# A change to a kernel

A Trainium2 kernel in raw Bass for eight cores. Each change is traced through the code before it is run; then its result is given, and at the end why.

## The inputs

From the reference program:

~~~python
kernel_name = 'mk_vit_tower_d2_tok_img768_r4_a6e4ff'
~~~

The reference program's inputs, by name, type and shape, before any split over the cores:

~~~text
x: float32 [32, 3, 96, 96]
L0_tok_W: float32 [192, 3, 16, 16]
L0_tok_b: float32 [192]
L0_attn_w_qkv: float32 [192, 576]
L0_attn_tab_vk: float32 [30, 16]
L0_attn_tab_hk: float32 [30, 16]
L0_attn_tab_vv: float32 [30, 16]
L0_attn_tab_hv: float32 [30, 16]
L0_attn_w_proj: float32 [192, 192]
L0_attn_b_proj: float32 [192]
L0_ffn_P: float32 [8, 192, 16]
L0_ffn_C: float32 [8, 64, 16]
L0_ffn_W1: float32 [8, 64, 16, 32]
L0_ffn_b1: float32 [8, 64, 32]
L0_ffn_W2: float32 [8, 64, 32, 16]
L0_ffn_b2: float32 [8, 64, 16]
L0_ffn_G1: float32 [128, 64]
L0_ffn_g1b: float32 [64]
L0_ffn_G2: float32 [64, 192]
L0_ffn_g2b: float32 [192]
L1_attn_norm_scale: float32 [192]
L1_attn_norm_bias: float32 [192]
L1_attn_W_attn: float32 [192, 576]
L1_attn_b_attn: float32 [576]
L1_attn_W_proj: float32 [192, 192]
L1_attn_b_proj: float32 [192]
L1_attn_sinks: float32 [12]
L1_attn_rezero: float32 [1]
L1_ffn_w_in: float32 [1024, 192]
L1_ffn_g_in: float32 [192]
L1_ffn_w_out: float32 [192, 512]
L1_ffn_g_out: float32 [512]
~~~

## The kernel

This version passes the check below. Parts that the changes do not touch are left out, as marked.

~~~python
import concourse.bass as bass
from concourse import mybir
from contextlib import ExitStack
F32, BF16 = mybir.dt.float32, mybir.dt.bfloat16
ACT, ALU, AX = mybir.ActivationFunctionType, mybir.AluOpType, mybir.AxisListType
CORES = 8
ALL_IMAGES, SIDE, PATCH = 32, 96, 16
IMAGES = ALL_IMAGES // CORES
GRID = SIDE // PATCH
TOK = GRID * GRID
NT = IMAGES * TOK
PER = 2
GROUPS = IMAGES // PER
GT = PER * TOK
E = 192
EC = E // 2
HEADS, HD = 12, 16
HP = 32
HG = HEADS // 4
QW = 64
NTW = (IMAGES - 1) * TOK + QW
PK = 3 * PATCH * PATCH // 128
ROWS, COLS = 7, 5
S_, R_, M_, H_, TOPK, G_ = 8, 16, 64, 32, 4, 64
CH = M_ * H_ // 128
UNITS = S_ * CH
HU = UNITS // 2
HELD = 48
W1_COLS = M_ * H_ + S_ * M_ * H_ // (S_ * R_)
FF = 512
LN_EPS, RMS_EPS, Q_EPS = 1e-5, 1e-6, 1e-5
NEG, TAKEN, SENTINEL = -1e30, -1e38, -3e38
ROUND = 1.5 * 2.0 ** 23
# ... lines 34 to 37 left out
MAIN, QUAD = 128, 32
LEFT = NT - MAIN
HALVES = 2
# ... lines 41 to 47 stand in the diff
    shape[axis] = n
    return ap.to_broadcast(shape)
def group(p):
    return slice(p * GT, (p + 1) * GT)
# ... lines 52 to 60 left out
KEY_SLOTS = ROWS + 1
class LayerNorm:
    def __init__(self, nc, tag, sem, sb, ps, banks, ident, eps, src, xnT, scale=None, bias=None):
        self.eps = eps
        self.nc, self.ps, self.banks, self.ident, self.src, self.xnT = nc, ps, banks, ident, src, xnT
        self.scale, self.bias = scale, bias
# ... lines 67 to 131 left out
class Attention:
    GROUP_COLS = 128
    TURNED = ((4, 5), (7, 6))
    SUMS = ((0, 1), (2, 3))
    def __init__(self, nc, tag, sem, sb, ps, ident, QT, KT, va, UT, start, rows, sinks=None):
        self.nc, self.ps, self.ident, self.QT, self.KT, self.va, self.UT = nc, ps, ident, QT, KT, va, UT
        self.start, self.sinks = start, sinks
        self.keys = TOK if sinks is None else TOK + 1
        self.probs = [sb(f"{tag}_probs{p}", [128, HEADS * QW]) for p in range(GROUPS)]
        self.pt = [sb(f"{tag}_probs_by_key{p}", [128, HEADS // 2, 128]) for p in range(GROUPS)]
        self.top, self.den = sb(f"{tag}_row_max", [128, GROUPS, HEADS]), sb(f"{tag}_row_sum", [128, GROUPS, HEADS])
# ... lines 143 to 148 stand in the diff
        self.turned_copied = [sem(f"{tag}_turned_copied{p}") for p in range(GROUPS)]
        self.sums_copied = [sem(f"{tag}_sums_copied{p}") for p in range(GROUPS)] if sinks is None else None
        self.n = 0
    def gpsimd(self, pool):
        for p in range(GROUPS):
            self.nc.gpsimd.memset(self.probs[p][:, :].rearrange("q (h x) -> q h x", x=QW)[:, :, self.keys:QW],
# ... lines 155 to 169 stand in the diff
            for bb in range(PER):
                at = g * NT + (p * PER + bb) * TOK
# ... lines 172 to 177 left out
    def turn(self, pe, p):
        pe.wait_ge(self.cleared, GROUPS)
        pe.wait_ge(self.exp_ready, p + 1)
        for n in range(HEADS // 2):
            pair = self.probs[p][:, n * 128:(n + 1) * 128]
            out = self.ps[:, self.TURNED[p][n // 4], n % 4 * 128:(n % 4 + 1) * 128]
            last = self.nc.tensor.transpose(out, pair, self.ident[:, :])
            if n == 3:
                last.then_inc(self.turned, 1)
        last.then_inc(self.turned, 1)
    def weighted_sums(self, pe, p):
        pe.wait_ge(self.shifted, GROUPS)
        pe.wait_ge(self.turned_copied[p], 2)
        for g in range(HG):
            for bb in range(PER):
                for j in range(4):
                    row, jj, quad = QW * (j % 2), j // 2, HP * out_quadrant(j)
                    at = g * GT + bb * TOK
                    out = self.ps[quad:quad + HP, self.SUMS[p][j % 2], at:at + TOK]
                    last = self.nc.tensor.matmul(out, self.va[row:row + TOK, p * PER + bb, 2 * g + jj, :],
                                                 self.pt[p][row:row + TOK, 2 * g + jj, QW * bb:QW * bb + TOK],
                                                 start=True, stop=True)
        last.then_inc(self.summed, 1)
    def spread_shares(self, pe, p, out):
        pe.wait_ge(self.share_ready, p + 1)
        queries = self.ident[:, :].rearrange("q (b x) -> q b x", x=QW)[:, :, 0:TOK]
        for g in range(HG):
            last = self.nc.tensor.matmul(images(out(g)), self.share[:, p, g, :, :].rearrange("q j d -> q (j d)"), queries,
                                         start=True, stop=True)
        last.then_inc(self.spread_done, 1)
    def by_head(self, ap):
        return ap.rearrange("q (j g) -> q j g", j=4)
    def scores_of(self, p):
        cols = p * self.GROUP_COLS
        return self.ps[:, 0:4, cols:cols + HG * self.keys].rearrange("q j (g k) -> q j g k", g=HG)
    def probs_of(self, p):
        return self.probs[p][:, :].rearrange("q (g j x) -> q j g x", j=4, g=HG)
    def shift(self, dve, p):
        nc, top = self.nc, self.top[:, p, :]
        dve.wait_ge(self.scored, GROUPS)
        nc.vector.reduce_max(self.by_head(top), self.scores_of(p), AX.X).then_inc(self.steps, 1)
        self.n += 1
        dve.wait_ge(self.steps, self.n)
        nc.vector.tensor_tensor(self.probs_of(p)[:, :, :, 0:self.keys], self.scores_of(p),
                                spread(self.by_head(top), 3, self.keys), ALU.subtract).then_inc(self.shifted, 1)
    def scalar_exp(self, act, p):
        act.wait_ge(self.shifted, p + 1)
        part = self.probs[p][:, :].rearrange("q (h x) -> q h x", x=QW)[:, :, 0:self.keys]
        self.nc.scalar.activation(part, part, ACT.Exp).then_inc(self.exp_ready, 1)
    def sum_up(self, dve, p):
        dve.wait_ge(self.exp_ready, p + 1)
        self.nc.vector.reduce_sum(self.by_head(self.den[:, p, :]), self.probs_of(p)[:, :, :, 0:self.keys], AX.X).then_inc(
            self.steps, 1)
        self.n += 1
        dve.wait_ge(self.steps, self.n)
        self.nc.vector.reciprocal(self.inverse[:, p, :].rearrange("q (g odd jj) -> q g jj odd", g=HG, odd=2),
                                  self.den[:, p, :].rearrange("q (jj odd g) -> q g jj odd", g=HG, odd=2)).then_inc(
            self.steps, 1)
        self.n += 1
        dve.wait_ge(self.steps, self.n)
        if self.sinks is not None:
            dve.wait_ge(self.cleared, GROUPS + 1)
        self.nc.vector.tensor_copy(self.share[:, p, :, :, 0:HD].rearrange("q g j d -> q (g j) d"),
                                   spread(self.inverse[:, p, :], 2, HD)).then_inc(self.share_ready, 1)
    def copy_turned(self, eng, copy, p, half):
        eng.wait_ge(self.turned, 2 * p + half + 1)
        first, last = 4 * half, (4, HEADS // 2)[half]
        copy(self.pt[p][:, first:last, :].rearrange("k n q -> k (n q)"),
             self.ps[:, self.TURNED[p][half], 0:(last - first) * 128]).then_inc(self.turned_copied[p], 1)
    def copy_sums(self, eng, copy, p, half):
        eng.wait_ge(self.summed, p + 1)
        rows = slice(64 * half, 64 * (half + 1))
        copy(self.UT[rows, :, group(p)], self.ps[rows, self.SUMS[p][half], 0:HG * GT].rearrange(
            "f (g q) -> f g q", g=HG)).then_inc(self.sums_copied[p], 1)
# ... lines 252 to 272 left out
X_LOADS = [(0, 1), (1, 2), (2, 4), (4, PK)]
EARLY_PACKS = ("w1", "qkv0", "places0", "keys0", "sums0")
def program(nc, ins, shapes, ins_types, out):
    with ExitStack() as ctx:
        def sem(name):
            return ctx.enter_context(nc.semaphore(name))
        def allocator(stack):
            return lambda name, shape, dt=F32: stack.enter_context(nc.sbuf_tensor(name, shape, dt))
        sb, opening, closing = allocator(ctx), ExitStack(), ExitStack()
        early, late = allocator(opening), allocator(closing)
        ps = ctx.enter_context(nc.psum_tensor("banks", [128, 8, 512], F32))
        held, tiles, loaded = {}, {}, {}
# ... lines 285 to 306 left out
        def await_pack(eng, pack):
            eng.wait_ge(loaded[pack], 16 * len(tiles[pack]))
# ... lines 309 to 311 left out
        ident = held["ident"]
        h0, h1, h2, h3 = (sb(f"h{k}", [GT, GROUPS, E]) for k in range(4))
        hb0, hb1, hb2 = (sb(f"h{k}_and_bias", [GT, GROUPS, E]) for k in range(3))
# ... lines 315 to 327 stand in the diff
        zT, z_rest = sb("zT", [128, MAIN + QUAD]), sb("z_rest", [128, NT])
# ... lines 329 to 336 left out
        marked_ready, e_exp, weighed = sem("scores_marked_ready"), sem("expert_exp_ready"), sem("experts_weighed")
        best_centred, best_exp_ready = sem("best_centred"), sem("best_exp_ready")
        share_steps, e_shared = sem("share_steps"), sem("expert_exp_shared")
        wt_turned, w_totalled = sem("weights_turned"), sem("w_totalled")
        wt_copied = [sem(f"weights_copied{h}") for h in range(HALVES)]
# ... lines 342 to 352 left out
        xnT0 = early("xnT0", [EC, 2, NTW])
# ... lines 354 to 360 stand in the diff
        q0_classed, q0_ready = sem("q0_classed"), sem("q0_ready")
        q0_by_column, q0_halved = sem("q0_by_column"), sem("q0_halved")
        o0_classed, o0_ready, out0_done = sem("o0_classed"), sem("o0_ready"), sem("out0_product")
        h1_ready, h2_ready, h3_ready = sem("h1_ready"), sem("h2_ready"), sem("h3_ready")
# ... lines 365 to 367 left out
        attn0 = Attention(nc, "a0", sem, early, ps, ident, QT0, KT0, va0, UT0, None, HD)
        opening.close()
        ctx.enter_context(closing)
        W = M_ + TOPK
        sc, marked = late("expert_scores", [128, HALVES, VH, W]), late("scores_marked", [128, HALVES, VH, W])
        best, wanted = late("best", [128, HALVES, VH, 8]), late("wanted", [128, HALVES, VH, 8])
        ex, best_exp = late("expert_exp", [128, HALVES, VH, M_]), late("best_exp", [128, HALVES, VH, TOPK])
        total = late("exp_total", [128, HALVES, VH])
        xnT2 = late("xnT2_and_ones", [EC + 1, 2, NTW])
# ... lines 377 to 386 stand in the diff
        q1_ready, k1_parts, k1_folded, k1_ready, v1_ready = (sem("q1_ready"), sem("k1_parts"), sem("k1_folded"),
                                                             sem("k1_ready"), sem("v1_ready"))
# ... lines 389 to 412 left out
        def head_columns(bank, rows=128):
            return ps[0:rows, bank, 0:HG * NT]
# ... lines 415 to 430 left out
        def weights_of(i):
# ... lines 432 to 439 stand in the diff
            n = len(heads) * NT
# ... lines 441 to 449 stand in the diff
        HALF = HH * M_
# ... lines 451 to 457 stand in the diff
            lo, hi = X_LOADS[k]
            eng.dma_start(emb[:, lo:hi, :], ins["emb"][:, lo:hi, :]).then_inc(emb_loaded[k], 16)
        with nc.Block() as block:
# ... lines 461 to 487 left out
            def _(pe):
# ... lines 489 to 514 left out
                for bank, w, done in ((4, "wq0", q0_done), (5, "wk0", k0_done)):
                    wide = held[w].shape[3]
                    for g in range(HG):
                        for a in range(2):
                            for first_row in range(0, 128, wide):
                                last = nc.tensor.matmul(ps[first_row:first_row + wide, bank, g * NT:(g + 1) * NT],
# ... lines 521 to 539 stand in the diff
                cols, to = position_classes(base[:, :]), [position_classes(head_columns(bank)) for bank in (6, 7)]
# ... lines 541 to 551 left out
                pe.wait_ge(q0_ready, 1)
# ... lines 553 to 576 stand in the diff
                                                stop=g == HG - 1)
                    last.then_inc(done, 1)
                stay_warm(2, 5)
                for p in range(GROUPS):
                    pe.wait_ge(o0_ready, p + 1)
                    project_out(p, held["wp0"], OT0, out0_done)
                await_pack(pe, "choice")
# ... lines 584 to 601 left out
                    last.then_inc(e_scored, 1)
# ... lines 603 to 616 stand in the diff
                    for qq in range(0, S_ // 2, 2):
# ... lines 618 to 631 left out
                def first(i):
                    if i == 1:
                        pe.wait_ge(z_copied, 2)
                    if i >= 3:
                        pe.wait_ge(mult_done, i - 2)
                    to, _ = by_bank(i)
                    for n, u in enumerate(sextet(i)):
                        half, c, j = unit(u)
                        s = HH * half + j
                        last = nc.tensor.matmul(to[:, n // 3, n % 3 * NT:(n % 3 + 1) * NT],
                                                w_stack[:, s, c * 128:(c + 1) * 128], z_stack[:, s, :], start=True,
                                                stop=True)
                    last.then_inc(h_done, 1)
                def second(k):
# ... lines 646 to 652 stand in the diff
                                             wt[0:M_, 2 * HH * half + j, :], start=half == 0, stop=False,
                                             skip_group_check=True)
                    pe.wait_ge(mult_done, (4 * k + 3) // 6 + 1)
                    for u in range(4 * k, 4 * k + 4):
                        j = unit(u)[2]
                        last = nc.tensor.matmul(to[HP * j:HP * j + R_, :], held["W2"][:, u * R_:(u + 1) * R_],
# ... lines 659 to 669 stand in the diff
                for i in range(SEXTETS):
# ... lines 671 to 674 left out
                    if i == TURN_AT + 1:
                        pe.wait_ge(wt_copied[1], 1)
# ... lines 677 to 685 stand in the diff
                pe.wait_ge(comb_ready, 1)
# ... lines 687 to 690 left out
                pe.wait_ge(gated_ready, 1)
# ... lines 692 to 731 stand in the diff
                for p in range(GROUPS):
                    pe.wait_ge(x_quantised, p + 1)
                    for a in range(2):
# ... lines 735 to 741 stand in the diff
                        for a in range(2):
# ... lines 743 to 750 left out
                for p in range(GROUPS):
                    pe.wait_ge(y_quantised, p + 1)
                    for a in range(4):
                        last = nc.tensor.transpose(bank_bf16(128, 2 + p, 4 * GT)[:, a * GT:(a + 1) * GT],
# ... lines 755 to 760 stand in the diff
                    last.then_inc(down_done, 1)
            @block.scalar
            def _(act):
# ... lines 764 to 773 left out
                nc.scalar.mul(base[:, :], head_columns(4), HD ** -0.5).then_inc(base_ready, 1)
# ... lines 775 to 796 stand in the diff
                    norm1.scalar(act, p)
# ... lines 798 to 813 left out
                for i in range(SEXTETS):
# ... lines 815 to 820 left out
                    if i == TURN_AT + 3:
                        act.wait_ge(wt_turned, 2)
                        copy_weights(nc.scalar.copy, 1, range(HH - 1), range(2))
# ... lines 824 to 838 stand in the diff
                preload(ACT.Sqrt, 2)
                await_pack(act, "attention1")
# ... lines 841 to 854 stand in the diff
                preload(ACT.Sqrt, 4)
                for p in range(GROUPS):
                    act.wait_ge(f_measured, 2 * p + 2)
# ... lines 858 to 863 stand in the diff
                def silu(p):
# ... lines 865 to 886 left out
            def _(dve):
# ... lines 888 to 901 left out
                for p in range(GROUPS):
                    dve.wait_ge(q0_halved, p + 1)
                    nc.vector.tensor_tensor(q_of_group(QT0[:, :], p), q_of_group(QT0[:, :], p),
                                            q_of_group(head_columns(6), p), ALU.add).then_inc(q0_ready, 1)
                attn0.shift(dve, 0)
# ... lines 907 to 920 stand in the diff
                    nc.vector.tensor_tensor(h1[:, p, :], ps[0:GT, 1 + p, 0:E], hb0[:, p, :], ALU.add).then_inc(h1_ready, 1)
# ... lines 922 to 950 left out
                def shares(h):
                    dve.wait_ge(best_exp_ready, h + 1)
                    nc.vector.reduce_sum(total[:, h, :], best_exp[:, h, :, :], AX.X).then_inc(share_steps, 1)
                    dve.wait_ge(share_steps, 2 * h + 1)
                    nc.vector.reciprocal(total[:, h, :], total[:, h, :]).then_inc(share_steps, 1)
# ... lines 956 to 963 stand in the diff
# ... lines 964 to 966 left out
# ... lines 967 to 994 stand in the diff
# ... lines 995 to 1035 left out
                def shared_out(p):
                    dve.wait_ge(attn1.summed, p + 1)
                    dve.wait_ge(share1_ready, p + 1)
                    for half in range(2):
                        rows = slice(64 * half, 64 * (half + 1))
# ... lines 1041 to 1052 stand in the diff
                    attended_again(p)
# ... lines 1054 to 1077 left out
                dve.wait_ge(f_rooted, GROUPS)
# ... lines 1079 to 1085 stand in the diff
                    dve.wait_ge(silu_ready, p + 1)
# ... lines 1087 to 1107 left out
                for p in range(GROUPS):
                    dve.wait_ge(down_done, p + 1)
                    nc.vector.scalar_tensor_tensor(res[:, p, :], ps[0:GT, p, 0:E], y_dq[:, p:p + 1], h3[:, p, :],
                                                   ALU.mult, ALU.add).then_inc(res_ready, 1)
            @block.gpsimd
# ... lines 1113 to 1119 stand in the diff
                    nc.gpsimd.tensor_tensor(dst[:, :, :], src[:, :, :], spread(bias, 1, GROUPS), ALU.add).then_inc(
# ... lines 1121 to 1163 left out
                attn1.gpsimd(pool)
# ... lines 1165 to 1178 stand in the diff
                nc.gpsimd.tensor_tensor(yg[:, 0, :], y[:, 0, :], held["gb_out"][0:GT, :], ALU.mult).then_inc(y0_gained, 1)
def laid_out(x, x_own, np, bf16):
# ... lines 1181 to 1185 left out
    tok_w = a["L0_tok_W"].reshape(E, PK, 128).transpose(1, 2, 0)
# ... lines 1187 to 1193 stand in the diff
        return w.reshape(2, EC, -1).transpose(1, 0, 2)
# ... lines 1195 to 1236 left out
    keys, halves = classes(a["L0_attn_tab_vk"], a["L0_attn_tab_hk"], False), z(2, 64, KEY_SLOTS, 4, HP)
# ... lines 1238 to 1264 left out
        for odd in range(2):
# ... lines 1266 to 1331 left out
    for core in range(CORES):
# ... lines 1333 to 1343 left out
~~~

## The check

Each version is built for the chip and then run in the instruction-level simulator with its race detector on. The run must end, and the outputs must be finite and agree with the reference within bounds. A version can fail by a data race, a semaphore race, a deadlock, NaN or inf, wrong values, a read of memory that it has not written, or a refusal by the build. The simulator fills memory that was never written with NaN and refuses most reads of bytes that still belong to an earlier tile.

## Change 1, to the kernel above

~~~diff
--- before.py
+++ after.py
@@ -41,7 +41,7 @@
 HH = S_ // HALVES
 VH = HH + 1
 W1_CHUNKS = 4
-W_CHUNKS, W_CHUNK, W_FROM, W_AT, TURN_AT = 4, 512, 6, 18, 4
+W_PIECES, W_WITH, W_AT, TURN_AT = ((0, 0, 1024), (0, 1024, 2048), (1, 0, 768)), (3, 4, 6), 9, 4
 def spread(ap, axis, n):
     ap = ap.unsqueeze(axis)
     shape = list(ap.shape)
@@ -143,6 +143,7 @@
         self.inverse = sb(f"{tag}_sums_inverse", [128, GROUPS, HEADS])
         self.share, self.share_ready = sb(f"{tag}_share", [128, GROUPS, HG, 4, rows]), sem(f"{tag}_share")
         self.spread_done = sem(f"{tag}_shares_spread")
+        self.masked, self.sunk = (sem(f"{tag}_masked"), sem(f"{tag}_sinks_set")) if sinks is not None else (None, None)
         self.cleared, self.scored, self.shifted = sem(f"{tag}_cleared"), sem(f"{tag}_scored"), sem(f"{tag}_shifted")
         self.steps, self.exp_ready = sem(f"{tag}_softmax_steps"), sem(f"{tag}_exp")
         self.turned, self.summed = sem(f"{tag}_turned"), sem(f"{tag}_summed")
@@ -155,15 +156,18 @@
                                   0.0).then_inc(self.cleared, 1)
         if self.sinks is not None:
             self.nc.gpsimd.memset(self.share[:, :, :, :, HD:], 0.0).then_inc(self.cleared, 1)
-    def start_scores(self, pe):
-        ident, mask, ones = self.start
+    def mask(self, pe):
+        ident, mask = self.start
         for j in range(4):
             to = self.ps[:, j, 0:GROUPS * self.GROUP_COLS].rearrange("q (p x) -> q p x", p=GROUPS)
-            self.nc.tensor.matmul(to[:, :, 0:HG * self.keys], ident, spread(mask, 1, GROUPS), start=True, stop=False,
-                                  skip_group_check=True)
-            self.nc.tensor.matmul(to[:, :, TOK:HG * self.keys:self.keys], ones,
-                                  spread(self.sinks[0:1, j * HG:(j + 1) * HG], 1, GROUPS), start=False, stop=False,
-                                  skip_group_check=True)
+            last = self.nc.tensor.matmul(to[:, :, 0:HG * self.keys], ident, spread(mask, 1, GROUPS), start=True,
+                                         stop=False, skip_group_check=True)
+        last.then_inc(self.masked, 1)
+    def set_sinks(self, act):
+        act.wait_ge(self.masked, 1)
+        sinks = self.sinks[:, :].rearrange("q (j g) -> q j g", j=4)
+        for p in range(GROUPS):
+            self.nc.scalar.copy(self.scores_of(p)[:, :, :, TOK], sinks).then_inc(self.sunk, 1)
     def scores(self, pe, p):
         cols = p * self.GROUP_COLS
         for g in range(HG):
@@ -315,13 +319,14 @@
         biases_added = sem("biases_added")
         scaled_bias, scaled_bias_ready = sb("bp1_times_rezero", [GT, E]), sem("bp1_times_rezero_ready")
         w_q = [sb("w_in_rounded", [EC, 2, 2 * FF], BF16), sb("w_out_rounded", [128, 4, E], BF16)]
-        w_sums, all_ones = sb("w_sums", [128, 2, W_CHUNKS]), sb("all_ones", [128, 128])
-        w_total, w_step, w_inv = sb("w_totals", [128, 2]), sb("w_steps", [128, 2]), sb("w_inverse", [128, 2])
+        w_sums, all_ones = sb("w_sums", [128, len(W_PIECES)]), sb("all_ones", [128, 128])
+        w_step, w_inv = sb("w_steps", [128, 2]), sb("w_inverse", [128, 2])
         w_unit = sb("w_units", [128, 2])
         sums_cleared, w_measured = sem("w_sums_cleared"), sem("w_measured")
-        w_scaled, w_rounded = sem("w_scaled"), sem("w_rounded")
+        w_scaled, w_clipped, w_rounded = sem("w_scaled"), sem("w_clipped"), sem("w_rounded")
         zeros, zeros_ready = sb("zeros", [128, 512], BF16), sem("zeros_ready")
         act_junk = sb("act_junk", [1, 9])
+        w_twice = sb("weights_twice", [128, HALVES, VH, 2, M_])
         w_stack = sb("w1_parts_by_row", [STACK, S_, M_ * H_], BF16)
         w1_cut, w1_stacked = sem("w1_cut"), sem("w1_parts_stacked")
         xnT1 = sb("xnT1", [EC, 2, NT])
@@ -354,7 +359,7 @@
         base, QT0, KT0 = early("q0_scaled", [128, HG * NT]), early("QT0", [128, HG * NT]), early("KT0", [128, HG * NT])
         va0, va0_started = early("va0", [128, IMAGES, HEADS // 2, HP]), sem("va0_started")
         UT0, OT0 = early("UT0", [128, HG, NT]), early("OT0", [HEADS // HG * HD, HG, NT])
-        share0, share0_ready = early("share0", [HEADS // HG * HD, HG, NT]), sem("share0_ready")
+        share0, share0_ready = early("share0", [HEADS // HG * HD, GROUPS, HG * GT]), sem("share0_ready")
         pads0, pads1 = sem("pads0_cleared"), sem("pads1_cleared")
         q0_done, k0_done, v0_done = sem("q0_product"), sem("k0_product"), sem("v0_product")
         base_ready, k0_ready, v0_ready = sem("q0_scaled"), sem("k0_ready"), sem("v0_ready")
@@ -377,10 +382,10 @@
         QT1, KT1 = late("QT1", [128, HG * NT]), late("KT1", [128, HG * NT])
         k1_roped = late("k1_roped_parts", [128, HG * NT])
         va1 = late("va1", [128, IMAGES, HEADS // 2, HP])
-        norm2 = LayerNorm(nc, "ln2", sem, late, ps, (3, 4), ident, held["eps"][0:GT, 0:1], h2, xnT2[:, :, 0:NT], held["norm_scale"],
+        norm2 = LayerNorm(nc, "ln2", sem, late, ps, (5, 6), ident, held["eps"][0:GT, 0:1], h2, xnT2[:, :, 0:NT], held["norm_scale"],
                           held["norm_bias"])
         attn1 = Attention(nc, "a1", sem, late, ps, ident, QT1, KT1, va1, None,
-                          (held["identb"][:, :], held["mask1"][:, :], all_ones[0:1, :]), HP, held["sinks"])
+                          (held["identb"][:, :], held["mask1"][:, :]), HP, held["sinks"])
         hiding = ExitStack()
         hidden = allocator(hiding)("hidden", [128, HELD * NT])
         q1_done, k1_done, v1_done = sem("q1_product"), sem("k1_product"), sem("v1_product")
@@ -432,8 +437,10 @@
             half, _, j = unit(6 * i)
             at = half * 2 * HH + (HH if unit(sextet(i)[-1])[0] != half else j)
             return wt[:, at:at + len(sextet(i)), :]
+        def place_of_turned(h, j):
+            return ((6, j * NT), (7, HALVES * NT), (6, 0))[0 if j < HH - 1 else 1 + h]
         def turned_weights(h, j):
-            bank, at = ((6, j * NT), (7, HALVES * NT), (6, 0))[0 if j < HH - 1 else 1 + h]
+            bank, at = place_of_turned(h, j)
             return ps[:, bank, at:at + NT]
         def copy_weights(copy, h, heads, reps):
             own = wt[:, 2 * HH * h:2 * HH * (h + 1), :].rearrange("p (r j) t -> p r (j t)", r=2)
@@ -441,9 +448,8 @@
             src = turned_weights(h, heads[0]) if n == NT else ps[:, 6, 0:n]
             copy(own[:, reps[0]:reps[-1] + 1, heads[0] * NT:heads[0] * NT + n],
                  spread(src, 1, len(reps))).then_inc(wt_copied[h], 1)
-        WEIGHT_CHUNKS = [(k, c) for k, n in enumerate((2 * 2 * FF, 4 * E)) for c in range(-(-n // W_CHUNK))]
-        def weight_totals():
-            return ps[:, 6, 512 - 2 * W_CHUNKS:512]
+        def weight_total(k):
+            return ps[:, 6, 510 + k:511 + k]
         def stay_warm(n, bank):
             for _ in range(n):
                 nc.tensor.matmul(ps[:, bank, :], zeros[:, 0:128], zeros[:, :], start=True, stop=True)
@@ -451,7 +457,7 @@
         SBANK = (6, 7)
         def preload(function, column):
             nc.scalar.activation(act_junk[0:1, column:column + 1], zeros[0:1, 0:1], function)
-        VBANK = 6
+        VBANK0, VBANK1 = 6, 7
         def bank_bf16(rows, bank, width):
             return ps[0:rows, bank, :].bitcast(BF16)[:, 0:width]
         def load_x(eng, k):
@@ -521,19 +527,21 @@
                                                         held[w][:, a, g, :], xnT0[:, a, 0:NT], start=a == 0, stop=a == 1,
                                                         skip_group_check=True)
                     last.then_inc(done, 1)
-                def values(xnT, step, w, done):
-                    for b in range(IMAGES):
+                def values(xnT, step, w, bank, done, of):
+                    for b in of:
                         for odd in range(2):
                             for a in range(2):
                                 last = nc.tensor.matmul(
-                                    ps[QW * odd:QW * (odd + 1), VBANK, b * EC:(b + 1) * EC], xnT[:, a, b * step:b * step + QW],
+                                    ps[QW * odd:QW * (odd + 1), bank, b * EC:(b + 1) * EC], xnT[:, a, b * step:b * step + QW],
                                     w[:, a, odd * EC:(odd + 1) * EC], start=a == 0, stop=a == 1)
                     last.then_inc(done, 1)
-                def by_classes(matrices, src, bank, done):
+                def by_classes(matrices, src, bank, done, meanwhile):
                     out = head_columns(bank, matrices.shape[2])
                     for n, (cols, to) in enumerate(zip(position_classes(src), position_classes(out))):
                         last = nc.tensor.matmul(to, matrices[:, n, :], cols, start=n == 0, stop=n == CLASSES - 1,
                                                 skip_group_check=True)
+                        if n == ROWS - 1:
+                            meanwhile()
                     last.then_inc(done, 1)
                 await_pack(pe, "keys0")
                 pe.wait_ge(base_ready, 1)
@@ -553,24 +561,22 @@
                 attn0.scores(pe, 0)
                 pe.wait_ge(q0_ready, 2)
                 attn0.scores(pe, 1)
-                values(xnT0, TOK, held["wv0"], v0_done)
-                stay_warm(3, 7)
-                pe.wait_ge(attn0.shifted, 1)
-                stay_warm(3, 7)
+                values(xnT0, TOK, held["wv0"], VBANK0, v0_done, range(IMAGES))
+                stay_warm(2, 7)
+                attn0.turn(pe, 0)
+                stay_warm(1, 7)
                 pe.wait_ge(v0_ready, 1)
-                attn0.turn(pe, 0)
                 attn0.turn(pe, 1)
-                pe.wait_ge(attn0.shifted, GROUPS)
-                stay_warm(2, 1)
-                for p in range(GROUPS):
-                    attn0.weighted_sums(pe, p)
-                    stay_warm(2, (4, 7)[p])
-                for p in range(GROUPS):
-                    attn0.spread_shares(pe, p, lambda g: ps[0:4 * HD, 4, g * NT + p * GT:g * NT + (p + 1) * GT])
+                attn0.weighted_sums(pe, 0)
+                stay_warm(1, 2)
+                attn0.weighted_sums(pe, 1)
+                shares_to = lambda p: lambda g: ps[0:4 * HD, 4 + p, g * GT:(g + 1) * GT]
+                attn0.spread_shares(pe, 0, shares_to(0))
                 await_pack(pe, "sums0")
                 for p in range(GROUPS):
                     attn0.await_sums(pe, p)
-                by_classes(held["value_classes"], UT0[:, :, :].rearrange("p g t -> p (g t)"), 0, o0_classed)
+                by_classes(held["value_classes"], UT0[:, :, :].rearrange("p g t -> p (g t)"), 0, o0_classed,
+                           lambda: attn0.spread_shares(pe, 1, shares_to(1)))
                 def project_out(p, w, src, done):
                     for g in range(HG):
                         last = nc.tensor.matmul(ps[0:GT, 1 + p, 0:E], src[:, g, group(p)], w[:, g, :], start=g == 0,
@@ -603,14 +609,15 @@
                 def turn_weights(h, heads):
                     pe.wait_ge(weighed, h + 1)
                     for j in heads:
-                        for k in range(2):
-                            nc.tensor.matmul(turned_weights(h, j)[M_ * k:M_ * (k + 1), 0:MAIN], ex[:, h, j, :],
-                                             ident[:, :], start=True, stop=True)
-                    for k in range(2):
-                        rows = slice(M_ * k, M_ * (k + 1))
-                        for j in heads:
-                            last = nc.tensor.matmul(turned_weights(h, j)[rows, MAIN:NT], ex[:, h, HH, :],
-                                                    ident[:, QUAD * j:QUAD * j + LEFT], start=True, stop=True)
+                        nc.tensor.transpose(turned_weights(h, j)[:, 0:MAIN], w_twice[:, h, j, :, :].rearrange(
+                            "t k m -> t (k m)"), ident[:, :])
+                    of_rest = ident[:, :].rearrange("t (j x) -> t j x", x=QUAD)
+                    for run in (heads[:HH - 1], heads[HH - 1:]):
+                        if run:
+                            bank, at = place_of_turned(h, run[0])
+                            to = ps[:, bank, at:at + len(run) * NT].rearrange("m (j t) -> m j t", t=NT)
+                            last = nc.tensor.matmul(to[:, :, MAIN:NT], w_twice[:, h, HH, :, :].rearrange("t k m -> t (k m)"),
+                                                    of_rest[:, run[0]:run[-1] + 1, 0:LEFT], start=True, stop=True)
                     last.then_inc(wt_turned, 1)
                 for n in range(3):
                     pe.wait_ge(z_cut, (1, 3, 4)[n])
@@ -646,7 +653,7 @@
                     half, c, _ = unit(4 * k)
                     to = ps[:, 7, half * NT:(half + 1) * NT]
                     if c == 0:
-                        pe.wait_ge(wt_copied[half], 3 - half)
+                        pe.wait_ge(wt_copied[half], 2)
                         for j in range(HH):
                             s = HH * half + j
                             nc.tensor.matmul(to[HP * j:HP * (j + 1), :], held["b2"][:, s * HP:(s + 1) * HP],
@@ -659,11 +666,12 @@
                                                 hidden[:, at_unit(u):at_unit(u) + NT], start=False,
                                                 stop=u % HU >= HU - 4, skip_group_check=True)
                     last.then_inc(y_done, 1)
-                for i in range(3):
+                for i in range(2):
                     first(i)
-                pe.wait_ge(share_steps, 2)
-                stay_warm(5, 6)
+                stay_warm(3, 4)
                 turn_weights(0, range(HH))
+                stay_warm(4, 4)
+                first(2)
                 await_pack(pe, "experts")
                 await_pack(pe, "w2")
                 quartets = 0
@@ -677,9 +685,11 @@
                         turn_weights(1, range(HH - 1, HH))
                     if i == W_AT:
                         pe.wait_ge(wt_copied[1], 2)
-                        pe.wait_ge(w_measured, len(WEIGHT_CHUNKS))
-                        nc.tensor.matmul(weight_totals(), all_ones[:, :], w_sums[:, :, :].rearrange("p k c -> p (k c)"),
-                                         start=True, stop=True).then_inc(w_totalled, 1)
+                        pe.wait_ge(w_measured, len(W_PIECES))
+                        for n, (k, _, _) in enumerate(W_PIECES):
+                            last = nc.tensor.matmul(weight_total(k), all_ones[:, :], w_sums[:, n:n + 1], start=n == 0,
+                                                    stop=n > 0, skip_group_check=True)
+                        last.then_inc(w_totalled, 1)
                     while quartets < UNITS // 4 and 4 * quartets + 3 <= sextet(i)[-1]:
                         second(quartets)
                         quartets += 1
@@ -692,40 +702,49 @@
                 for p in range(GROUPS):
                     nc.tensor.matmul(ps[0:GT, 1 + p, 0:E], gated[:, group(p)], held["G2"][:, :], start=True,
                                      stop=True).then_inc(g2_done, 1)
-                stay_warm(11, 7)
+                stay_warm(4, 7)
+                pe.wait_ge(h2_ready, GROUPS)
+                await_pack(pe, "attention1")
+                attn1.mask(pe)
+                stay_warm(5, 7)
                 for p in range(GROUPS):
                     norm2.tensor(pe, p)
-                await_pack(pe, "attention1")
                 pe.wait_ge(pads1, 2)
                 norm2.await_tokens(pe)
-                for bank, w, done in ((5, "wk1", k1_done), (6, "wq1", q1_done)):
-                    for g in range(HG):
-                        for a in range(2):
-                            last = nc.tensor.matmul(ps[:, bank, g * NT:(g + 1) * NT], held[w][:, a, g, :],
-                                                    xnT2[:, a, 0:NT], start=a == 0, stop=a == 1)
-                    last.then_inc(done, 1)
+                def heads_of(w, bank, g):
+                    for a in range(2):
+                        last = nc.tensor.matmul(ps[:, bank, g * NT:(g + 1) * NT], held[w][:, a, g, :], xnT2[:, a, 0:NT],
+                                                start=a == 0, stop=a == 1)
+                    return last
+                for g in range(HG):
+                    last = heads_of("wk1", 5, g)
+                last.then_inc(k1_done, 1)
+                for g in range(HG - 1):
+                    heads_of("wq1", 6, g)
                 pe.wait_ge(k1_parts, 1)
                 nc.tensor.matmul(head_columns(4), held["fold"][:, :], k1_roped[:, :], start=True, stop=True).then_inc(
                     k1_folded, 1)
-                attn1.start_scores(pe)
-                stay_warm(1, 7)
+                heads_of("wq1", 6, HG - 1).then_inc(q1_done, 1)
+                values(xnT2, TOK, held["wv1"], VBANK1, v1_done, range(PER))
+                pe.wait_ge(attn1.sunk, GROUPS)
                 pe.wait_ge(q1_ready, 1)
                 pe.wait_ge(k1_ready, 1)
                 attn1.scores(pe, 0)
                 attn1.scores(pe, 1)
-                values(xnT2, TOK, held["wv1"], v1_done)
-                pe.wait_ge(attn1.shifted, 1)
-                stay_warm(3, 7)
+                values(xnT2, TOK, held["wv1"], VBANK1, v1_done, range(PER, IMAGES))
+                stay_warm(3, 5)
                 attn1.turn(pe, 0)
-                stay_warm(2, 7)
+                stay_warm(1, 6)
                 pe.wait_ge(v1_ready, 1)
+                attn1.turn(pe, 1)
+                shares_to = lambda p: lambda g: ps[:, 4 + p, g * GT:(g + 1) * GT]
+                pe.wait_ge(attn1.turned_copied[0], 2)
+                attn1.spread_shares(pe, 0, shares_to(0))
                 attn1.weighted_sums(pe, 0)
-                attn1.turn(pe, 1)
-                for p in range(GROUPS):
-                    attn1.spread_shares(pe, p, lambda g: ps[:, 4 + p, g * GT:(g + 1) * GT])
+                attn1.spread_shares(pe, 1, shares_to(1))
                 attn1.weighted_sums(pe, 1)
                 for p in range(GROUPS):
-                    stay_warm(2, 7)
+                    stay_warm((0, 2)[p], 7)
                     pe.wait_ge(o1_ready, 2 * p + 2)
                     project_out(p, held["wp1"], OT1, out1_done)
                 stay_warm(18, 7)
@@ -735,7 +754,7 @@
                         last = nc.tensor.transpose(bank_bf16(EC, 2 + p, 2 * GT)[:, a * GT:(a + 1) * GT],
                                                    xq[:, p, a * EC:(a + 1) * EC], held["identb"][0:GT, 0:GT])
                     last.then_inc(x_turned, 1)
-                pe.wait_ge(w_rounded, 6)
+                pe.wait_ge(w_rounded, 1)
                 for p in range(GROUPS):
                     pe.wait_ge(x_copied, p + 1)
                     for n in (1, 0):
@@ -755,6 +774,7 @@
                                                    yq[:, p, a * 128:(a + 1) * 128], held["identb"][0:GT, 0:GT])
                     last.then_inc(y_turned, 1)
                     pe.wait_ge(y_copied, p + 1)
+                    pe.wait_ge(w_rounded, 2)
                     for a in range(4):
                         last = nc.tensor.matmul(ps[0:GT, p, 0:E], yqT[p][:, a * GT:(a + 1) * GT], w_q[1][:, a, :],
                                                 start=a == 0, stop=a == 3)
@@ -775,22 +795,23 @@
                 act.wait_ge(q0_by_column, 1)
                 for p in range(GROUPS):
                     nc.scalar.copy(q_of_group(QT0[:, :], p), q_of_group(head_columns(7), p)).then_inc(q0_halved, 1)
-                def copy_values(va, done, ready):
-                    act.wait_ge(done, 1)
-                    nc.scalar.copy(va[:, :, :, 0:HD], ps[:, VBANK, 0:IMAGES * EC].rearrange(
+                def copy_values(va, bank, done, times, ready):
+                    act.wait_ge(done, times)
+                    nc.scalar.copy(va[:, :, :, 0:HD], ps[:, bank, 0:IMAGES * EC].rearrange(
                         "k (b h d) -> k b h d", b=IMAGES, d=HD)).then_inc(ready, 1)
+                attn0.scalar_exp(act, 0)
                 act.wait_ge(va0_started, 1)
-                copy_values(va0, v0_done, v0_ready)
-                attn0.scalar_exp(act, 0)
+                copy_values(va0, VBANK0, v0_done, 1, v0_ready)
                 attn0.scalar_exp(act, 1)
                 attn0.copy_turned(act, nc.scalar.copy, 0, 1)
+                attn0.copy_turned(act, nc.scalar.copy, 1, 0)
                 attn0.copy_turned(act, nc.scalar.copy, 1, 1)
-                attn0.copy_sums(act, nc.scalar.copy, 0, 0)
-                attn0.copy_sums(act, nc.scalar.copy, 0, 1)
-                attn0.copy_sums(act, nc.scalar.copy, 1, 0)
-                act.wait_ge(attn0.spread_done, GROUPS)
-                nc.scalar.copy(share0[:, :, :].rearrange("f g t -> f (g t)"), head_columns(4)[0:4 * HD, :]).then_inc(
-                    share0_ready, 1)
+                for p in range(GROUPS):
+                    for half in range(2):
+                        attn0.copy_sums(act, nc.scalar.copy, p, half)
+                for p in range(GROUPS):
+                    act.wait_ge(attn0.spread_done, p + 1)
+                    nc.scalar.copy(share0[:, p, :], ps[0:4 * HD, 4 + p, 0:HG * GT]).then_inc(share0_ready, 1)
                 preload(ACT.Sqrt, 7)
                 norm1.scalar_roots(act)
                 for p in range(GROUPS):
@@ -824,15 +845,14 @@
                     if i == TURN_AT + 4:
                         act.wait_ge(wt_turned, 3)
                         copy_weights(nc.scalar.copy, 1, range(HH - 1, HH), range(2))
-                    if i == W_FROM:
+                    if i == W_WITH[0]:
                         await_pack(act, "ffn")
                         act.wait_ge(sums_cleared, 2)
-                    if i >= W_FROM and (i - W_FROM) % 2 == 0 and (i - W_FROM) // 2 < len(WEIGHT_CHUNKS):
-                        k, c = WEIGHT_CHUNKS[(i - W_FROM) // 2]
-                        flat = held[("w_in", "w_out")[k]].rearrange("p a n -> p (a n)")
-                        cols = slice(c * W_CHUNK, min((c + 1) * W_CHUNK, flat.shape[1]))
-                        nc.scalar.activation(w_q[k][:, :, :].rearrange("p a n -> p (a n)")[:, cols], flat[:, cols], ACT.Abs,
-                                             accum_out=w_sums[0:flat.shape[0], k, c:c + 1]).then_inc(w_measured, 1)
+                    if i in W_WITH:
+                        n = W_WITH.index(i)
+                        k, lo, hi = W_PIECES[n]
+                        w, to = (ap[:].rearrange("p a n -> p (a n)")[:, lo:hi] for ap in (held[("w_in", "w_out")[k]], w_q[k]))
+                        nc.scalar.activation(to, w, ACT.Abs, accum_out=w_sums[0:w.shape[0], n:n + 1]).then_inc(w_measured, 1)
                 act.wait_ge(g1_done, 1)
                 nc.scalar.activation(gated[:, :], ps[0:G_, 0, 0:NT], ACT.Gelu_apprx_tanh,
                                      bias=held["g1b"]).then_inc(gated_ready, 1)
@@ -841,14 +861,22 @@
                 act.wait_ge(pads1, 2)
                 norm2.scalar_roots(act)
                 norm2.scalar(act, 0)
+                attn1.set_sinks(act)
+                def round_weights(k):
+                    act.wait_ge(w_clipped, 2 * k + 2)
+                    w = held[("w_in", "w_out")[k]]
+                    nc.scalar.activation(w_q[k][:], w, ACT.Identity, bias=held["eps"][0:w.shape[0], 3:4]).then_inc(
+                        w_rounded, 1)
+                round_weights(0)
                 act.wait_ge(k1_folded, 1)
                 nc.scalar.copy(KT1[:, :], head_columns(4)).then_inc(k1_ready, 1)
                 preload(ACT.Exp, 3)
                 attn1.scalar_exp(act, 0)
-                copy_values(va1, v1_done, v1_ready)
-                attn1.copy_turned(act, nc.scalar.copy, 0, 0)
+                copy_values(va1, VBANK1, v1_done, 2, v1_ready)
                 attn1.scalar_exp(act, 1)
-                attn1.copy_turned(act, nc.scalar.copy, 1, 0)
+                for p in range(GROUPS):
+                    for half in range(2):
+                        attn1.copy_turned(act, nc.scalar.copy, p, half)
                 for p in range(GROUPS):
                     act.wait_ge(attn1.spread_done, p + 1)
                     nc.scalar.copy(share1[:, p, :], ps[:, 4 + p, 0:HG * GT]).then_inc(share1_ready, 1)
@@ -858,6 +886,7 @@
                     nc.scalar.activation(f_root[:, p:p + 1], f_mv[:, p, 1:2], ACT.Sqrt, bias=held["eps"][0:GT, 2:3],
                                          scale=1.0 + RMS_EPS).then_inc(f_rooted, 1)
                 preload(ACT.Silu, 5)
+                round_weights(1)
                 def copy_x(p):
                     act.wait_ge(x_turned, p + 1)
                     nc.scalar.copy(xqT[p][:, :], bank_bf16(EC, 2 + p, 2 * GT)).then_inc(x_copied, 1)
@@ -907,14 +936,13 @@
                 attn0.shift(dve, 1)
                 attn0.copy_turned(dve, nc.vector.tensor_copy, 0, 0)
                 attn0.sum_up(dve, 0)
-                attn0.copy_turned(dve, nc.vector.tensor_copy, 1, 0)
                 attn0.sum_up(dve, 1)
-                attn0.copy_sums(dve, nc.vector.tensor_copy, 1, 1)
-                dve.wait_ge(share0_ready, 1)
                 dve.wait_ge(o0_classed, 1)
                 for p in range(GROUPS):
+                    dve.wait_ge(share0_ready, p + 1)
                     nc.vector.tensor_tensor(OT0[:, :, group(p)], head_columns(0)[0:64, :].rearrange(
-                        "f (g t) -> f g t", g=HG)[:, :, group(p)], share0[:, :, group(p)], ALU.mult).then_inc(o0_ready, 1)
+                        "f (g t) -> f g t", g=HG)[:, :, group(p)], share0[:, p, :].rearrange("f (g t) -> f g t", g=HG),
+                                            ALU.mult).then_inc(o0_ready, 1)
                 dve.wait_ge(biases_added, 1)
                 def attended(p):
                     dve.wait_ge(out0_done, p + 1)
@@ -956,8 +984,10 @@
                 def weigh(h):
                     dve.wait_ge(e_shared, h + 1)
                     dve.wait_ge(marked_ready, h + 1)
-                    nc.vector.scalar_tensor_tensor(ex[:, h, :, :], marked[:, h, :, 0:M_], TAKEN, ex[:, h, :, :],
-                                                   ALU.is_lt, ALU.mult).then_inc(weighed, 1)
+                    for k in range(2):
+                        last = nc.vector.scalar_tensor_tensor(w_twice[:, h, :, k, :], marked[:, h, :, 0:M_], TAKEN,
+                                                              ex[:, h, :, :], ALU.is_lt, ALU.mult)
+                    last.then_inc(weighed, 1)
                 find_best(0)
                 centre_best(0)
                 shares(0)
@@ -967,28 +997,23 @@
                 weigh(0)
                 shares(1)
                 dve.wait_ge(wt_turned, 1)
-                for r in range(2):
-                    copy_weights(nc.vector.tensor_copy, 0, range(HH - 1), range(r, r + 1))
+                copy_weights(nc.vector.tensor_copy, 0, range(HH - 1), range(2))
                 for i in range(SEXTETS):
                     if i == 1:
                         mark(1)
                     if i == 3:
                         weigh(1)
                     if i == 0:
-                        dve.wait_ge(wt_copied[0], 3)
+                        dve.wait_ge(wt_copied[0], 2)
                     if sextet(i)[-1] >= HU and 6 * i <= HU:
                         dve.wait_ge(wt_copied[1], 2)
                     if i == W_AT + 1:
                         dve.wait_ge(w_totalled, 1)
-                        nc.vector.reduce_sum(w_total[:, :], weight_totals().rearrange("p (k c) -> p k c", k=2),
-                                             AX.X).then_inc(w_scaled, 1)
+                        for k, size in enumerate((E * 2 * FF, E * FF)):
+                            nc.vector.tensor_scalar(w_step[:, k:k + 1], weight_total(k), 1.0 / size, Q_EPS,
+                                                    ALU.mult, ALU.max).then_inc(w_scaled, 1)
                     if i == W_AT + 2:
-                        dve.wait_ge(w_scaled, 1)
-                        for k, size in enumerate((E * 2 * FF, E * FF)):
-                            nc.vector.tensor_scalar(w_step[:, k:k + 1], w_total[:, k:k + 1], 1.0 / size, Q_EPS, ALU.mult,
-                                                    ALU.max).then_inc(w_scaled, 1)
-                    if i == W_AT + 3:
-                        dve.wait_ge(w_scaled, 3)
+                        dve.wait_ge(w_scaled, 2)
                         nc.vector.reciprocal(w_inv[:, :], w_step[:, :]).then_inc(w_scaled, 1)
                         nc.vector.tensor_scalar(w_unit[:, :], w_step[:, :], 1.0 / 127.0, None, ALU.mult).then_inc(w_scaled, 1)
                     if 6 * i >= HELD:
@@ -1041,12 +1066,10 @@
                         nc.vector.tensor_tensor(OT1[rows, :, group(p)], ps[rows, attn1.SUMS[p][half], 0:HG * GT].rearrange(
                             "f (g q) -> f g q", g=HG), share1[rows, p, :].rearrange("f (g q) -> f g q", g=HG),
                                                 ALU.mult).then_inc(o1_ready, 1)
-                attn1.shift(dve, 0)
-                attn1.shift(dve, 1)
-                attn1.copy_turned(dve, nc.vector.tensor_copy, 0, 1)
-                attn1.sum_up(dve, 0)
-                attn1.sum_up(dve, 1)
-                attn1.copy_turned(dve, nc.vector.tensor_copy, 1, 1)
+                for p in range(GROUPS):
+                    attn1.shift(dve, p)
+                for p in range(GROUPS):
+                    attn1.sum_up(dve, p)
                 for p in range(GROUPS):
                     shared_out(p)
                 for p in range(GROUPS):
@@ -1079,7 +1102,7 @@
                 inverted = n = greatest(f_root, f_amax, f_inverse, x_steps, 2)
                 for p in range(GROUPS):
                     n = quantise(p, xg, f_inverse, xq, x_steps, n, x_quantised)
-                dve.wait_ge(w_scaled, 5)
+                dve.wait_ge(w_scaled, 4)
                 value_of_step(f_root, f_amax, 0, f_dq, x_steps, inverted)
                 def gate(p):
                     dve.wait_ge(units_ready, 1)
@@ -1113,7 +1136,7 @@
             def _(pool):
                 nc.gpsimd.memset(xnT0[:, :, NT:NTW], 0.0).then_inc(pads0, 1)
                 attn0.gpsimd(pool)
-                nc.gpsimd.memset(w_sums[:, :, :], 0.0).then_inc(sums_cleared, 1)
+                nc.gpsimd.memset(w_sums[:, :], 0.0).then_inc(sums_cleared, 1)
                 nc.gpsimd.memset(all_ones[:, :], 1.0).then_inc(sums_cleared, 1)
                 def add_bias(dst, src, ready, bias):
                     pool.wait_ge(ready, GROUPS)
@@ -1165,14 +1188,12 @@
                 await_pack(pool, "attention1")
                 nc.gpsimd.tensor_scalar(scaled_bias[:, :], held["bp1"][:, :], held["rezero"][0:GT, :], None,
                                         ALU.mult).then_inc(scaled_bias_ready, 1)
-                pool.wait_ge(w_scaled, 4)
+                pool.wait_ge(w_scaled, 3)
                 for k, w in enumerate((held["w_in"], held["w_out"])):
                     nc.gpsimd.tensor_scalar(w, w, w_inv[0:w.shape[0], k:k + 1], ROUND, ALU.mult, ALU.add).then_inc(
-                        w_rounded, 1)
-                    pool.wait_ge(w_rounded, 3 * k + 1)
-                    nc.gpsimd.tensor_scalar(w, w, ROUND + 1.0, ROUND - 1.0, ALU.min, ALU.max).then_inc(w_rounded, 1)
-                    pool.wait_ge(w_rounded, 3 * k + 2)
-                    nc.gpsimd.tensor_scalar(w_q[k][:], w, ROUND, None, ALU.subtract).then_inc(w_rounded, 1)
+                        w_clipped, 1)
+                    pool.wait_ge(w_clipped, 2 * k + 1)
+                    nc.gpsimd.tensor_scalar(w, w, ROUND + 1.0, ROUND - 1.0, ALU.min, ALU.max).then_inc(w_clipped, 1)
                 pool.wait_ge(scaled_bias_ready, 1)
                 add_bias(hb2, h2, h2_ready, scaled_bias[:, :])
                 pool.wait_ge(y_ready, 1)
@@ -1187,7 +1208,7 @@
     out["emb"] = np.concatenate([xt, tok_w], axis=2).transpose(1, 0, 2)
     def by_token(v):
         return np.broadcast_to(v, (GT, v.shape[-1]))
-    out["eps"] = np.broadcast_to(np.array([LN_EPS, RMS_EPS, LN_EPS * RMS_EPS], f), (128, 3))
+    out["eps"] = np.broadcast_to(np.array([LN_EPS, RMS_EPS, LN_EPS * RMS_EPS, -ROUND], f), (128, 4))
     out["tok_b"], out["bp0"] = by_token(a["L0_tok_b"]), by_token(a["L0_attn_b_proj"])
     out["g2b"], out["bp1"] = by_token(a["L0_ffn_g2b"]), by_token(a["L1_attn_b_proj"])
     def rows(w):
~~~

### Trace

1. The hunks in the diff's order:
   - Constants: `W_CHUNKS` and the related names give way to `W_PIECES`, `W_WITH`, `W_AT = 9`.
   - Attention: `start_scores` is split into `mask` (PE, banks 0-3) and `set_sinks` (ACT), with semaphores `masked` and `sunk`.
   - Buffers: `w_sums` becomes [128, 3]; `w_total` goes; `w_twice` [128, 2, 5, 2, 64] and the semaphore `w_clipped` are new.
   - `share0` is now by group; norm2 moves to banks 5 and 6.
   - Helpers: `place_of_turned`, `weight_total` (bank 6, columns 510 and 511), `VBANK0 = 6`, `VBANK1 = 7`.
   - PE, layer 0: `values` and `by_classes` take new arguments; the turns, sums and spreads are reordered; group 1's shares go to bank 5.
   - PE, experts: weights are turned from `w_twice`, and the weight totals accumulate.
   - PE, layer 1: mask, values and spreads are reordered; the `w_rounded` counts become 1 and 2.
   - ACT: copies are reordered; weights are measured in three pieces and rounded through `Identity` with a bias from `eps` column 3.
   - DVE: fewer copies; `weigh` runs twice; scale steps lose the reduction.
   - Pool: the last rounding step is removed. Host: `eps` gains a column.

2. Weight pieces. `w_in` has 2 * 1024 = 2048 columns, cut 0-1024 and 1024-2048; `w_out` has 4 * 192 = 768. ACT makes three increments of `w_measured`, at i = 3, 4, 6, and PE waits for 3 at i = 9. Do the three matmuls into 510, 510, 511 keep the first sum? Only n = 0 has `start=True`. The second adds where the bit is set, and the third finds its bit clear at 511 and overwrites, as the Trainium skill's PSUM page describes. The sums are right.

3. `w_scaled` counts: two `tensor_scalar` increments, the reciprocal gives 3, the unit gives 4. DVE waits for 2 before the reciprocal, Pool for 3, and the later DVE wait is for 4. `w_clipped` rises to 2 for k = 0 and 4 for k = 1; Pool's inner waits are 1 and 3, and ACT's are `2 * k + 2` = 2 and 4. PE's `w_rounded` waits of 1 and 2 match one increment per `round_weights`. No cycle appears here.

4. Layer 0, progress. PE issues `values` into bank 6, then `turn(0)`, which needs `exp_ready` 1. ACT now runs `scalar_exp(act, 0)` before `copy_values`, and it needs only `shifted` 1 from DVE. PE then waits for `v0_ready`, which ACT raises next, and `turn(1)` needs `exp_ready` 2. `weighted_sums(0)` needs `turned_copied[0]` at 2: one from DVE's `copy_turned(..., 0, 0)`, one from ACT's `(0, 1)`. Group 1's two copies are both on ACT. The order advances without a deadlock.

5. Layer 0, banks of the turns. `TURNED[0]` is (4, 5) and `TURNED[1]` is (7, 6). Bank 6 holds the values until `v0_ready`, which PE awaits before `turn(1)`. `stay_warm(1, 7)` comes before `turn(1)` writes bank 7. `stay_warm(1, 2)` writes bank 2 after `shifted` reached 2, so the scores have been read, and before `weighted_sums(1)` writes it. These close.

6. Layer 0, banks of the shares. `shares_to = lambda p: lambda g: ps[0:4 * HD, 4 + p, g * GT:(g + 1) * GT]` puts group 0 in bank 4 and group 1 in bank 5, rows 0-63, columns 0-72, 72-144, 144-216. Are these banks free when written? Their turned data was copied before `weighted_sums(0)` passed its wait for `turned_copied[0]`. The writes themselves are safe.

7. Who reads bank 5? ACT does, in `act.wait_ge(attn0.spread_done, p + 1)` followed by `nc.scalar.copy(share0[:, p, :], ps[0:4 * HD, 4 + p, 0:HG * GT])`. For p = 1 it waits for `spread_done` 2, which PE raises at the last matmul of `spread_shares(1)`. That spread sits inside `by_classes`, at n = ROWS - 1 = 6.

8. What does PE do to bank 5 after that? The remaining class matmuls go to bank 0, then `last.then_inc(done, 1)` raises `o0_classed`. `project_out` is only defined there. The next instruction is the unchanged `stay_warm(2, 5)`, which issues `nc.tensor.matmul(ps[:, bank, :], zeros[:, 0:128], zeros[:, :], start=True, stop=True)` twice with bank 5: all 128 partitions and all 512 columns, zeros over the shares of group 1.

9. Is there a wait between them? After `spread_shares(1)` PE's next wait is `pe.wait_ge(o0_ready, p + 1)`, which stands after `stay_warm(2, 5)`. The `await_sums` waits precede `by_classes`, so they come before the spread of group 1 and cannot cover ACT's later read. `share0_ready` is awaited only by DVE. Before the change both groups used bank 4, so this filler touched a bank without live shares.

10. What happens on a schedule? ACT must first finish the copy of group 0, then start its copy from bank 5, while PE proceeds through a few matmuls to the filler. ACT's read and PE's write name the same bank and the same partitions 0-63 with no semaphore between them. The Trainium skill's PSUM page says that a TensorE write and a ScalarE read on one bank and quadrant at once collide, and that engines must be kept apart by semaphore. If the filler lands first, group 1's shares are zero as well.

11. Remaining places, briefly. In layer 1 the mask writes banks 0-3 after `h2_ready` 2, which covers the g2 reads of banks 1 and 2. `set_sinks` waits for `masked`, and PE awaits `sunk` 2 before scoring. `spread_shares(1)` uses bank 5, but the next fillers after it use bank 7, whose turned data was copied before `weighted_sums(1)`. In `weigh`, only the second instruction increments; the skill states that the VectorE queue is strict FIFO, and both are on it. `w_twice` adds 2 * 5 * 2 * 64 * 4 = 5120 bytes per partition; the total cannot be formed from the printed lines. Whether `held["sinks"]` has 128 rows also rests on lines left out.

12. Weighing. The pair in steps 7 and 8 is unordered in every run: ACT's read of bank 5 for `share0[:, 1, :]` against PE's `stay_warm(2, 5)`. The race detector should report it in layer 0, before any output is compared, so wrong values would come later. No printed line shows a build refusal. The forecast is a data race on PSUM bank 5.

Verdict before the run: it fails with a data race (chance of passing: 4 in 100).

### Result

The version failed with a data race.

~~~text
PsumBankConflict: PSUM bank conflict (core 0): Activation READ(banks) and the earlier PE WRITE(banks) both use PSUM bank 5, partitions 0-31, and nothing orders them: the earlier instruction is PE instruction #228 and engine Activation is only synchronized with PE instructions through #220.
Prior Instruction I-345 :  PE Matmult out=[dt.float32@banks_set+2560:[[4096, 128], [1, 512]]] in=[dt.bfloat16@zeros_set:[[512, 128], [1, 512]], dt.bfloat16@zeros_set:[[512, 128], [1, 128]]] start_tensor_calc=True stop_tensor_calc=True tile_size=(128, 128) tile_position=(0, 0) 
Current Instruction I-1104 : ACT TensorCopy wait:S[a0_shares_spread]>=2 out=[dt.float32@share0_set+216:[[432, 64], [1, 216]]] in=[dt.float32@banks_set+2560:[[4096, 64], [1, 216]]]  update:S[share0_ready]++1
~~~

## Trying a fix

Step 8 found it. PE instruction #228 is a zero matmul of `stay_warm(2, 5)`; ACT's `share0` copy, after `a0_shares_spread` reaches 2, is ordered only through #220. The filler needs a drained bank: 7 qualifies, because `weighted_sums(1)` waited for both copies of group 1's turned probabilities.

~~~diff
--- before.py
+++ after.py
@@ -583,5 +583,5 @@
                                                 stop=g == HG - 1)
                     last.then_inc(done, 1)
-                stay_warm(2, 5)
+                stay_warm(2, 7)
                 for p in range(GROUPS):
                     pe.wait_ge(o0_ready, p + 1)
~~~

Bank 5 now keeps group 1's shares until DVE, having waited for `share0_ready` 2, raises `o0_ready` 2. Bank 7's last readers finished before `weighted_sums(1)`, so the moved filler meets none. Counts and space stay as they were. The risk is a second fault that this early stop hid: the expert fillers in bank 4, layer 1's fillers in banks 5 and 6, or the sinks written by ACT. The printed waits appear to cover these, though the experts' banks rest on left-out lines. Chance of passing: 82 in 100.

The patched version passed the check.

The run confirms that moving the filler to bank 7 clears the conflict and that the faults feared in the forecast do not show in the simulator; the patched version was not run on a chip. The patch cures the fault: no wait is added, and both filler matmuls and the separate bank for group 1's shares stay. The bank is the one thing altered. A wait of PE for `share0_ready` 2 before the filler would also order the two accesses, but it would hold PE.

## Why change 1 failed

The rule is on the Trainium skill's PSUM page: TensorE and ScalarE may not touch one bank and quadrant at once, so a semaphore has to separate a filler from the last read of its bank. Before the change both groups' shares went to bank 4, so the filler met no live shares. On a chip the filler can also collide with the read or replace the shares by zeros; not run.

The trace in hindsight. The forecast was right, by the right cause. Steps 7 to 9 decided it: bank 5's reader, the filler that follows the spread, and the missing wait between them.

Step 11's doubts about the space for `w_twice` and the rows of `held["sinks"]` rested on left-out lines; the patched version passes with both unchanged, which settles them for the build and the simulator. The same pass bears out, in the simulator only, the progress and counts of steps 3 and 4.

To carry over. When a change moves a live result to another PSUM bank, list every warm-up matmul that writes that bank, unchanged ones included. For each one that PE issues after the result is written, find the wait that puts it after the result's last read.
